# A change to a kernel

A Trainium2 kernel in Tile for eight cores. Each change is traced through the code before it is run; then its result is given, and at the end why.

## The inputs

From the reference program:

~~~python
kernel_name = 'mk_metaformer_d1_conv_nchw384_r4_bbacc4'
~~~

The reference program's inputs, by name, type and shape, before any split over the cores:

~~~text
x: bfloat16 [4, 96, 56, 56]
L0_conv_xl: bfloat16 [1]
L0_conv_qkv_w: bfloat16 [288, 96]
L0_conv_proj_w: bfloat16 [96, 96]
L0_conv_proj_b: bfloat16 [96]
L0_ffn_gate_w: bfloat16 [96, 4]
L0_ffn_gate_b: bfloat16 [4]
L0_ffn_w1: bfloat16 [4, 96, 384]
L0_ffn_b1: bfloat16 [4, 384]
L0_ffn_w2: bfloat16 [4, 384, 96]
L0_ffn_b2: bfloat16 [4, 96]
~~~

## The kernel

This version passes the check below.

~~~python
import numpy as np
import ml_dtypes
import concourse.bass as bass
import concourse.tile as tile
from concourse import mybir
from concourse.libnrt import PhysicalAddress, ArmIdentity
from concourse.replica_groups import get_dma_mask_from_physical
F32 = mybir.dt.float32
BF16 = mybir.dt.bfloat16
ALU = mybir.AluOpType
ACT = mybir.ActivationFunctionType
AX = mybir.AxisListType
C = 96
NT = 16
P = 128
NW = 49
WARM = (6, 1, 8, 2, 6, 0, 0, 4, 5, 0, 5, 3, 1, 2, 1, 0, (0, 2, 0), 0)
def input_shard_spec():
    return {"x": (("core_a", "core_b"), None, "hbm", None)}
def window0(i):
    return min(2 * (i % 4), 5)
def _consts():
    cols = {}
    parts = []
    off = 0
    def add(name, a):
        nonlocal off
        full = np.zeros((128, a.shape[1]), np.float32)
        full[: a.shape[0]] = a
        cols[name] = (off, off + a.shape[1], a.shape[0])
        off += a.shape[1]
        parts.append(full)
    add("c96", 96.0 * np.eye(96) - 1.0)
    add("ident", np.eye(128))
    add("ones", np.ones((128, 1)))
    cols["early"] = (0, off, 128)
    hd = np.arange(96) // 12
    add("hm", (hd[:, None] == np.arange(8)[None, :]).astype(np.float32))
    add("dg", (np.arange(52)[:, None] // 4 == np.arange(13)[None, :]).astype(np.float32))
    p = np.arange(P)
    mask, p7, vm = [], [], []
    for i in range(NT):
        w = 2 * (i % 4) + p // 64
        ok = (w < 7) & ((i < 12) | (p % 64 < 32))
        k = window0(i) + np.arange(12) % 4
        w = np.minimum(w, 6)[:, None]
        mask.append(np.where((k >= w) & (k <= w + 2), 0.0, -1e30))
        vm.append(ok[:, None].astype(np.float32))
        p7.append((ok[:, None] & (w == np.arange(7))) / 64.0)
    add("p7", np.concatenate(p7, 1))
    add("vm", np.concatenate(vm, 1))
    add("mask", np.concatenate(mask, 1))
    g = np.zeros((6, 9))
    g[1:6, 1:8] = 1
    add("ing", g.reshape(1, 54))
    return np.concatenate(parts, 1).astype(ml_dtypes.bfloat16), cols
def kernel(tc, ins, outs):
    nc = tc.nc
    out = outs[0]
    arr, cols = _consts()
    NCC = arr.shape[1]
    ctab = nc.inline_tensor(arr, name="consttab")
    x_d = ins["x"][0].rearrange("c h w -> c (h w)")
    by_logical = {ArmIdentity(q, n=128).logical: ArmIdentity(q, n=128).pa for q in range(128)}
    with tc.sbuf_pool(name="sb", bufs=1) as sb, tc.psum_pool(name="ps", bufs=1) as ps, (
        tc.manual_schedule(
            engines={
                mybir.EngineType.PE, mybir.EngineType.Activation, mybir.EngineType.DVE,
                mybir.EngineType.Pool,
            }
        )
    ):
        nc.scalar.preload_act_table_set("natural_log_exp_and_others")
        def bank(b, name, shape, dt=F32):
            return ps.tile(shape, dt, name=name, offset=2048 * b)
        def opened(recv):
            cm = tc.collective(
                replica_groups=[list(range(8))], shared_outs=[recv], sems=1,
                alternate_barrier_sems=True,
            )
            return cm, cm.__enter__()
        def swap(block, recv, pairs):
            cm, col = block
            (sem,) = col.sems
            for arm in tc.SwitchCoreId([mybir.EngineType.Pool], n=128):
                rank = arm.logical % 8
                peer = by_logical[arm.logical - rank + (rank ^ 1)]
                for to, of in pairs:
                    col.remote_dma(
                        to, of, remote_sem=sem, pid=peer.pnc, routing_id=peer.rid,
                        dma_engine_mask=get_dma_mask_from_physical(
                            arm.pa.phys, peer.phys
                        ),
                    )
                n = bin(get_dma_mask_from_physical(peer.phys, arm.pa.phys)).count("1")
                col.wait_inc(sem, n * len(pairs), acquire=[recv])
            cm.__exit__(None, None, None)
        sfr = sb.tile([C, 2, 7], F32, name="sfr")
        first_swap = opened(sfr[:])
        wz = sb.tile([128, 512], BF16, name="wz")
        nc.vector.memset(wz[:], 0.0)
        def warm(n, cols=512, b=7):
            w = bank(b, "warm", [128, 512])
            for _ in range(n):
                nc.tensor.matmul(
                    w[:, 0:cols], wz[:, 0:128], wz[:, 0:cols], start=True, stop=True
                )
        warm(6)
        XN = sb.tile([C, 1568], BF16, name="XN")
        cst = sb.tile([128, NCC], BF16, name="cst")
        ne = cols["early"][1]
        nc.sync.dma_start(out=XN[:, 0:784], in_=x_d[:, 0:784])
        nc.scalar.dma_start(out=XN[:, 784:], in_=x_d[:, 784:])
        nc.sync.dma_start(out=cst[:, :ne], in_=ctab[:, 0:ne])
        nc.scalar.dma_start(out=cst[:, ne:], in_=ctab[:, ne:])
        def cc(name, rows=None):
            a, b, r = cols[name]
            return cst[: (rows or r), a:b]
        qkvw = sb.tile([C, 3, C], BF16, name="qkvw")
        qv = ins["L0_conv_qkv_w"].rearrange("(h s d) c -> s h d c", s=3, d=12)
        pw = sb.tile([C, C], BF16, name="pw")
        gwt = sb.tile([C, 4], BF16, name="gwt")
        pbt = sb.tile([C, 1], BF16, name="pbt")
        gbt = sb.tile([128, 4], BF16, name="gbt")
        nc.sync.dma_start(out=gwt[:], in_=ins["L0_ffn_gate_w"][:, :])
        for s in range(3):
            nc.sync.dma_start(out=qkvw[:, s, :], in_=qv[s])
        nc.sync.dma_start(out=pw[:], in_=ins["L0_conv_proj_w"][:, :])
        nc.sync.dma_start(out=pbt[:], in_=ins["L0_conv_proj_b"].rearrange("(c o) -> c o", o=1))
        nc.sync.dma_start(
            out=gbt[:],
            in_=ins["L0_ffn_gate_b"].rearrange("(o e) -> o e", o=1).broadcast_to([128, 4]),
        )
        W1 = sb.tile([C + 1, 4, 384], BF16, name="W1")
        nc.sync.dma_start(out=W1[0:C], in_=ins["L0_ffn_w1"].rearrange("e d h -> d e h"))
        nc.sync.dma_start(
            out=W1[C : C + 1], in_=ins["L0_ffn_b1"].rearrange("(o e) h -> o e h", o=1)
        )
        W2 = sb.tile([128, 4, 3, C], BF16, name="W2")
        for e in range(4):
            nc.sync.dma_start(
                out=W2[:, e], in_=ins["L0_ffn_w2"][e].rearrange("(k p) d -> p k d", p=128)
            )
        B2 = sb.tile([65, C], BF16, name="B2")
        nc.gpsimd.memset(B2[:], 0.0)
        nc.sync.dma_start(
            out=B2[:52], in_=ins["L0_ffn_b2"][:, :].unsqueeze(0).broadcast_to([13, 4, C])
        )
        pid_sp = nc.sync.partition_id()
        pid_dve = nc.vector.partition_id()
        half = pid_dve % 2
        other = (pid_dve + 1) % 2
        def const(name, v):
            t = sb.tile([128, 1], F32, name=name)
            nc.vector.memset(t[:], v)
            return t
        eps1 = const("eps1", 1e-6)
        eps2 = const("eps2", 1e-5)
        sfp = sb.tile([C, 6, 9], BF16, name="sfp")
        nc.vector.memset(sfp[:], 0.0)
        XO = sb.tile([C, 1664], BF16, name="XO")
        AT = sb.tile([65, 1664], BF16, name="AT")
        sq2 = sb.tile([C, 1664], BF16, name="sq2")
        TT = sb.tile([C + 1, 1568], BF16, name="TT")
        nc.vector.memset(AT[:], 0.0)
        nc.gpsimd.memset(XO[:, 1568:], 0.0)
        xcs = sb.tile([P, NT, 128], BF16, name="xcs")
        xn = sb.tile([P, NT, 128], BF16, name="xn")
        sq1 = sb.tile([C, 2048], BF16, name="sq1")
        XT = sb.tile([C, 2048], BF16, name="XT")
        for t in (XT, sq1):
            nc.gpsimd.memset(
                t[:, 0:1536].rearrange("c (q y) -> c q y", y=512)[:, :, 448:512], 0.0
            )
            nc.gpsimd.memset(t[:, 1536:], 0.0)
        nc.gpsimd.memset(xcs[:, :, 96:128], 0.0)
        nc.gpsimd.memset(xn[:, :, 96:128], 0.0)
        ones = sb.tile([P, 128], BF16, name="ones")
        nc.gpsimd.memset(ones[:], 1.0)
        Sown = sb.tile([C, 7, 2, 7], F32, name="Sown")
        nc.gpsimd.memset(Sown[:], 0.0)
        Srec = sb.tile([C, 7, 2, 7], F32, name="Srec")
        nc.gpsimd.memset(Srec[:, 0:2], 0.0)
        igt = sb.tile([C, 105], BF16, name="igt")
        nc.gpsimd.memset(igt[:, 104:105], 1.0)
        Ad = sb.tile([P, 4 * 234], BF16, name="Ad")
        nc.gpsimd.memset(Ad[:], 0.0)
        nc.gpsimd.tensor_copy(igt[:, 0:96], cc("ident")[:C, :C])
        Wvm = sb.tile([C, 8, C], BF16, name="Wvm")
        nc.gpsimd.tensor_tensor(
            Wvm[:],
            qkvw[:, 2, :].unsqueeze(1).broadcast_to([C, 8, C]),
            cc("hm").unsqueeze(2).broadcast_to([C, 8, C]),
            ALU.mult,
        )
        qm = sb.tile([C, 9, 36], BF16, name="qm")
        aT = sb.tile([NW, 8, 6, 9], BF16, name="aT")
        po = sb.tile([65, 105], BF16, name="po")
        poc = sb.tile([65, C], BF16, name="poc")
        MT = sb.tile([65, 128], BF16, name="MT")
        GR = ((0, 448), (448, 896), (896, 1344), (1344, 1568))
        offs = (half * 1120, half * 224 + 448, other * 672 + 224, other * 1344)
        def windows(t, q):
            if q < 3:
                return t[:, 512 * q : 512 * q + 448]
            return t[:, 1536:1984].rearrange("c (w y) -> c w y", y=64)[:, :, 0:32]
        def by_window(ap):
            return ap.rearrange("c (r w k) -> c w r k", w=7, k=8)
        for q in range(4):
            a, b = GR[q]
            dst = windows(XT, q)
            nc.vector.tensor_copy(
                dst.rearrange("c (w r k) -> c w r k", w=7, k=8) if q < 3
                else dst.rearrange("c w (r k) -> c w r k", k=8),
                by_window(XN[:, bass.ds(offs[q], b - a)]),
            )
        rs = sb.tile([P, NT], F32, name="rs")
        lnv = sb.tile([P, NT], F32, name="lnv")
        prs = sb.tile([P, NT, 7], BF16, name="prs")
        pss = bank(5, "pss", [128, NT])
        def tiles(q):
            return range(4 * q, 4 * q + 4)
        def ssum(q):
            for i in tiles(q):
                nc.tensor.matmul(
                    pss[:, i : i + 1], sq1[:, i * P : i * P + P], cc("ones")[:C, :],
                    start=True, stop=True,
                )
        def chan(q):
            a, b = GR[q]
            pxc = bank(q % 3, "pxc", [C, 512])[:, 0 : b - a]
            if q == 3:
                pxc = pxc.rearrange("c (w y) -> c w y", w=7)
            nc.tensor.matmul(pxc, cc("c96", C), windows(XT, q), start=True, stop=True)
            nc.scalar.activation(windows(sq1, q), pxc, ACT.Square, scale=1.0 / 96.0)
        def toks(q):
            n = len(tiles(q))
            pxt = bank((3, 4, 6, 3)[q], "pxt", [128, 512])[:, 0 : 96 * n].rearrange(
                "p (t c) -> p t c", c=96
            )
            for t, i in enumerate(tiles(q)):
                nc.tensor.matmul(
                    pxt[:, t, :], XT[:, i * P : i * P + P], cc("c96", C),
                    start=True, stop=True,
                )
            dst = xcs[:, 4 * q : 4 * q + n, 0:96]
            if q == 2:
                nc.scalar.activation(dst, pxt, ACT.Copy, scale=1.0 / 96.0)
            else:
                nc.vector.tensor_scalar(dst, pxt, 1.0 / 96.0, None, ALU.mult)
        chan(0)
        chan(1)
        toks(0)
        chan(2)
        ssum(0)
        toks(1)
        chan(3)
        ssum(1)
        toks(2)
        toks(3)
        ssum(2)
        ssum(3)
        pgc = bank(1, "pgc", [C, 4])
        nc.tensor.matmul(pgc[:], cc("c96", C), gwt[:], start=True, stop=True)
        psw = bank(2, "psw", [C, 2, C])
        for s in range(2):
            nc.tensor.matmul(
                psw[:, s, :], qkvw[:, s, :], cc("ident")[:C, :C], start=True, stop=True
            )
        nc.scalar.activation(lnv[:], pss[:P], ACT.Ln, bias=eps1[:P], scale=1.0 / 96.0)
        nc.scalar.activation(rs[:], lnv[:], ACT.Exp, scale=-0.5)
        nc.scalar.copy(igt[:, 96:100], pgc[:])
        warm(WARM[0], 256)
        nc.vector.tensor_tensor(
            prs[:],
            cc("p7").rearrange("p (t k) -> p t k", k=7),
            rs[:].unsqueeze(2).broadcast_to([P, NT, 7]),
            ALU.mult,
        )
        nc.gpsimd.tensor_tensor(
            xn[:, 8:16, 0:96], xcs[:, 8:16, 0:96],
            rs[:, 8:16].unsqueeze(2).broadcast_to([P, 8, 96]), ALU.mult,
        )
        def normalize(t0, t1):
            for i in range(t0, t1):
                nc.scalar.activation(
                    xn[:, i, 0:96], xcs[:, i, 0:96], ACT.Copy, scale=rs[:, i : i + 1]
                )
        normalize(0, 3)
        psf = [bank((6, 0)[j], "psf", [128, 14]) for j in range(2)]
        for j, qs in enumerate(((3, 2), (1, 0))):
            for q in qs:
                for i in tiles(q):
                    nc.tensor.matmul(
                        psf[j][:, 7 * (q % 2) : 7 * (q % 2) + 7], xcs[:, i, :], prs[:, i, :],
                        start=(i in (12, 4)), stop=True, skip_group_check=True,
                    )
        sfs = sb.tile([C, 2, 7], F32, name="sfs")
        nc.vector.tensor_copy(sfs[:], psf[0][:C].rearrange("c (a b) -> c a b", b=7))
        swap(first_swap, sfr[:], [(sfr[:], sfs[:])])
        nc.scalar.copy(sfp[:, 1:3, 1:8], psf[1][:C].rearrange("c (a b) -> c a b", b=7))
        nc.vector.tensor_copy(sfp[:, 3, 1:8], sfs[:, 0, :])
        second_swap = opened(Srec[:, 2:7])
        normalize(3, 8)
        for t in (qm, aT, po, poc, MT):
            nc.gpsimd.memset(t[:], 0.0)
        nc.gpsimd.memset(sq2[:, 1568:], 0.0)
        nc.gpsimd.memset(TT[C : C + 1, :], 1.0)
        nc.vector.tensor_tensor(igt[:, 100:104], pgc[:], igt[:, 96:100], ALU.subtract)
        rss = sb.tile([P, NT], F32, name="rss")
        nc.vector.tensor_scalar(rss[:], rs[:], float(C) ** -0.5, None, ALU.mult)
        WV = sb.tile([C, 8, 105], BF16, name="WV")
        warm(WARM[1], 256)
        NE = 105
        E = sb.tile([P, NT, 12], F32, name="E")
        sm = sb.tile([P, NT], F32, name="sm")
        rsum = sb.tile([P, NT], F32, name="rsum")
        mx = sb.tile([P, NT], F32, name="mx")
        d = sb.tile([P, NT, 12], F32, name="d")
        HG = ((0, 8), (8, 16))
        def masks(g):
            t0, t1 = HG[g]
            pl = bank(3 + g, "pl", [128, 512])[:, 0 : 12 * (t1 - t0)]
            nc.tensor.matmul(
                pl, cc("ident")[:P, :], cc("mask")[:, 12 * t0 : 12 * t1],
                start=True, stop=True, skip_group_check=True,
            )
            return pl
        def logits(g, pl):
            t0, t1 = HG[g]
            pl3 = pl.rearrange("p (t k) -> p t k", k=12)
            for i in range(t0, t1):
                q = i // 4
                nc.tensor.matmul(
                    pl3[:, i - t0, :],
                    XT[:, i * P : i * P + P],
                    sfp[:, q : q + 3, window0(i) : window0(i) + 4],
                    start=False, stop=True, skip_group_check=True,
                )
            return pl3[:P]
        pl1 = masks(1)
        pl0 = logits(0, masks(0))
        psp = bank(0, "psp", [C, NE])
        nc.tensor.matmul(psp[:], pw[:], igt[:], start=True, stop=True)
        psb = bank(1, "psb", [1, NE])
        nc.tensor.matmul(psb[:], pbt[:], igt[:], start=True, stop=True)
        g0, g1 = (slice(a, b) for a, b in HG)
        nc.vector.tensor_reduce(mx[:, g0], pl0, AX.X, ALU.max)
        nc.vector.tensor_tensor(sfp[:, 4, 1:8], sfs[:, 1, :], sfr[:, 1, :], ALU.add)
        nc.vector.tensor_copy(sfp[:, 5, 1:8], sfr[:, 0, :])
        warm(WARM[9], 256)
        pl1 = logits(1, pl1)
        def b12(a):
            return a.unsqueeze(2).broadcast_to([P, a.shape[1], 12])
        def shift(gs, pl3):
            nc.vector.tensor_tensor(d[:, gs, :], pl3, b12(mx[:, gs]), ALU.subtract)
        def scale(gs):
            nc.vector.tensor_tensor(d[:, gs, :], d[:, gs, :], b12(rss[:, gs]), ALU.mult)
            nc.scalar.activation(E[:, gs, :], d[:, gs, :], ACT.Exp)
        band = Ad[:].rearrange("p (q y) -> p q y", y=234)[:, :, 0:224].rearrange(
            "p q (t k) -> p q t k", k=56
        )[:, :, :, 0:27].rearrange("p q t (r c) -> p q t r c", c=9)[:, :, :, :, 0:4]
        def norm_rows(q0, q1):
            for q in range(q0, q1):
                g = slice(4 * q, 4 * q + 4)
                nc.vector.tensor_tensor(
                    band[:, q],
                    E[:, g, :].rearrange("p t (r c) -> p t r c", c=4),
                    rsum[:, g].unsqueeze(2).unsqueeze(3).broadcast_to([P, 4, 3, 4]),
                    ALU.mult,
                )
        pSA = bank(5, "pSA", [128, 2, 64])
        def sums(t0, t1):
            for v in range(2):
                for i in range(t0, t1):
                    q, t = i // 4, i % 4
                    st = window0(i)
                    one = (
                        ones[:] if q < 3 and t < 3
                        else cc("vm")[:, i : i + 1].broadcast_to([P, 128])
                    )
                    nc.tensor.matmul(
                        pSA[:, v, 9 * q : 9 * q + 27].rearrange("p (r c) -> p r c", c=9)[
                            :, :, st : st + 4
                        ],
                        xn[:, i, :] if v == 0 else one,
                        band[:, q, t],
                        start=(i == 0 and v == 0), stop=True, skip_group_check=True,
                    )
        shift(g0, pl0)
        scale(g0)
        nc.vector.tensor_reduce(mx[:, g1], pl1, AX.X, ALU.max)
        wT = sb.tile([C, 2, C], BF16, name="wT")
        nc.scalar.copy(wT[:], psw[:])
        pT = sb.tile([C, NE], BF16, name="pT")
        nc.scalar.copy(pT[:], psp[:])
        pbe = sb.tile([1, NE], BF16, name="pbe")
        nc.scalar.copy(pbe[:], psb[:])
        warm(WARM[2], 256)
        pwvs = []
        for g in range(2):
            pwv = bank((2, 0)[g], "pwv", [C, 4, NE])
            for h in range(4):
                nc.tensor.matmul(
                    pwv[:, h, :], Wvm[:, 4 * g + h, :], pT[:], start=True, stop=True
                )
            pwvs.append(pwv)
        warm(WARM[15], 256)
        shift(g1, pl1)
        nc.vector.tensor_reduce(sm[:, g0], E[:, g0, :], AX.X, ALU.add)
        scale(g1)
        nc.vector.reciprocal(rsum[:, g0], sm[:, g0])
        norm_rows(0, 2)
        sums(0, 8)
        nc.vector.tensor_reduce(sm[:, g1], E[:, g1, :], AX.X, ALU.add)
        nc.vector.reciprocal(rsum[:, g1], sm[:, g1])
        warm(WARM[14], 256)
        for q in (2, 3):
            norm_rows(q, q + 1)
            sums(4 * q, 4 * q + 4)
        for g in range(2):
            nc.scalar.copy(WV[:, 4 * g : 4 * g + 4, :], pwvs[g][:])
        inner = (
            pSA[:C, :, 0:54].rearrange("c v (a b) -> c a v b", b=9)[:, 1:6, :, 1:8]
        )
        Ssend = sb.tile([C, 5, 2, 7], F32, name="Ssend")
        nc.vector.tensor_copy(Ssend[:, ::-1], inner)
        for (a, b), off in zip(GR, offs):
            nc.vector.tensor_copy(XO[:, a:b], XN[:, bass.ds(off, b - a)])
        swap(second_swap, Srec[:, 2:7], [(Srec[:, 2:7], Ssend[:])])
        nc.scalar.copy(Sown[:, 0:5, 0, :], inner[:, :, 0, :])
        nc.scalar.activation(Sown[:, 0:5, 1, :], inner[:, :, 1, :], ACT.Copy, bias=1e-12)
        B2blk = sb.tile([65, 13, C], BF16, name="B2blk")
        nc.gpsimd.tensor_tensor(
            B2blk[:],
            B2[:].unsqueeze(1).broadcast_to([65, 13, C]),
            cc("dg", 65).unsqueeze(2).broadcast_to([65, 13, C]),
            ALU.mult,
        )
        for g in range(2):
            ptr = bank((6, 0)[g], "ptr", [54, 1024], BF16)
            for t in range(8):
                i = 8 * g + t
                lo = 225 * (i // 4) + 56 * (i % 4) - window0(i)
                nc.tensor.transpose(
                    ptr[:, t * P : t * P + P], Ad[:, lo : lo + 54], cc("ident")
                )
            for q in (2 * g, 2 * g + 1):
                rows = 4 if q == 3 else 8
                nc.scalar.copy(
                    by_window(AT[:54, GR[q][0] : GR[q][1]]),
                    ptr[:, 512 * (q % 2) : 512 * (q % 2) + 448].rearrange(
                        "k (w r c) -> k w r c", w=7, c=8
                    )[:, :, 0:rows, :],
                )
        warm(WARM[4], 256)
        St = sb.tile([C, 7, 2, 7], F32, name="St")
        nc.vector.tensor_tensor(St[:], Sown[:], Srec[:], ALU.add)
        ra = sb.tile([C, 7, 7], F32, name="ra")
        nc.vector.reciprocal(ra[:], St[:, :, 1, :])
        sft = sb.tile([C, 7, 7], BF16, name="sft")
        nc.vector.tensor_tensor(sft[:], St[:, :, 0, :], ra[:], ALU.mult)
        sfl = sft[:].rearrange("c a b -> c (a b)")
        pq = bank(1, "pq", [C, 35])
        pk = bank(2, "pk", [C, NW])
        nc.tensor.matmul(pq[:], wT[:, 0, :], sfl[:, 0:35], start=True, stop=True)
        nc.tensor.matmul(pk[:], wT[:, 1, :], sfl, start=True, stop=True)
        HGR = ((0, 3), (3, 6), (6, 8))
        for h0, h1 in HGR:
            nc.vector.scalar_tensor_tensor(
                qm[:, h0:h1, 0:35],
                pq[:].unsqueeze(1).broadcast_to([C, h1 - h0, 35]),
                12.0 ** -0.5,
                cc("hm")[:, h0:h1].unsqueeze(2).broadcast_to([C, h1 - h0, 35]),
                ALU.mult, ALU.mult,
            )
        kb = sb.tile([C, NW], BF16, name="kb")
        nc.scalar.copy(kb[:], pk[:])
        VP8 = sb.tile([NW, 8, NE], BF16, name="VP8")
        def values(g):
            pvp = bank((3, 4)[g], "pvp", [NW, 4, NE])
            nc.tensor.matmul(
                pvp[:].rearrange("n h o -> n (h o)"), sfl,
                WV[:, 4 * g : 4 * g + 4, :].rearrange("c h o -> c (h o)"),
                start=True, stop=True,
            )
            return pvp
        G = 108
        pvps = [values(0)]
        plg = []
        for i in range(3):
            plg.append(bank((5, 7, 1)[i], f"plg{i}", [G, NW]))
            nc.tensor.matmul(
                plg[i][:], qm[:, 3 * i : 3 * i + 3, :].rearrange("c a b -> c (a b)"), kb[:],
                start=True, stop=True, skip_group_check=True,
            )
        pvps.append(values(1))
        warm(WARM[17], 256, 6)
        NTK = 13
        LCH = ((0, 512), (512, 1024), (1024, 1536), (1536, 1568))
        CH = ((0, 512), (512, 1024), (1024, 1344), (1344, 1568))
        TL = [(128 * t, 128) for t in range(10)] + [(1280, 64), (1344, 128), (1472, 96)]
        CT = ((0, 4), (4, 8), (8, 11), (11, 13))
        L = [bank(k, f"L{k}", [C, 512]) for k in range(3)]
        sx = bank(6, "sx", [128, 512])
        pg = sx[:, 0:117].rearrange("p (t g) -> p t g", g=9)
        pxd = sx[:C, 128:160]
        pxs = [L[0][:], L[1][:], L[2][:], pxd]
        def rewarm(n):
            for _ in range(n):
                nc.tensor.matmul(
                    sx[:, 256:512], wz[:, 0:128], wz[:, 0:256], start=False, stop=True,
                    skip_group_check=True,
                )
        def spread_heads(i):
            n = (3, 3, 2)[i]
            src = pats[i][:].rearrange("n (h m) -> n h m", m=36)[:, 0:n, 0:35].rearrange(
                "n h (a b) -> n h a b", b=7
            )
            eng = nc.vector.tensor_copy if i < 2 else nc.scalar.copy
            eng(aT[:, 3 * i : 3 * i + n, 1:6, 1:8], src)
        amx = sb.tile([G, 3], F32, name="amx")
        ae = sb.tile([G, 3, NW], F32, name="ae")
        asm = sb.tile([G, 3], F32, name="asm")
        at = sb.tile([G, 3, NW], BF16, name="at")
        pats = []
        for i in range(3):
            nc.vector.tensor_reduce(amx[:, i : i + 1], plg[i][:], AX.X, ALU.max, negate=True)
            nc.scalar.activation(
                ae[:, i, :], plg[i][:], ACT.Exp, bias=amx[:, i : i + 1],
                accum_out=asm[:, i : i + 1],
            )
        for g in range(2):
            nc.scalar.copy(VP8[:, 4 * g : 4 * g + 4, :], pvps[g][:])
        for k in (0,):
            a, b = LCH[k]
            nc.tensor.matmul(pxs[k], cc("c96", C), XO[:, a:b], start=True, stop=False)
        for i in range(3):
            nc.vector.reciprocal(asm[:, i : i + 1], asm[:, i : i + 1])
            nc.vector.tensor_scalar(
                at[:, i, :], ae[:, i, :], asm[:, i : i + 1], None, ALU.mult
            )
            if i:
                spread_heads(i - 1)
            pats.append(bank((5, 7, 3)[i], "pat", [NW, G], BF16))
            nc.tensor.transpose(pats[i][:], at[:, i, :], cc("ident")[:G, :G])
            if i == 0:
                nc.tensor.matmul(
                    pxs[2], cc("c96", C), XO[:, 1024:1536], start=True, stop=False
                )
            if i == 1:
                for t, (a, n) in enumerate(TL):
                    nc.tensor.matmul(
                        pg[:, t, :], XO[:, a : a + 128], igt[:, 96:105],
                        start=(t == 0), stop=True, skip_group_check=True,
                    )
                nc.tensor.matmul(
                    pxd, cc("c96", C), XO[:, 1536:1568], start=False, stop=True,
                    skip_group_check=True,
                )
            rewarm(WARM[16][i])
        spread_heads(2)
        ppo = bank(4, "ppo", [54, NE])
        nc.tensor.matmul(ppo[:], cc("ing"), pbe[:], start=True, stop=False)
        for h in range(8):
            if h == 6:
                nc.tensor.matmul(
                    pxs[1], cc("c96", C), XO[:, 512:1024], start=True, stop=False
                )
                rewarm(WARM[6])
            nc.tensor.matmul(
                ppo[:], aT[:, h].rearrange("n a b -> n (a b)"), VP8[:, h, :],
                start=False, stop=(h == 7),
            )
        rewarm(WARM[7])
        nc.vector.tensor_scalar(
            poc[:54], ppo[:, 0:96], 96.0, ppo[:, 104:105], ALU.mult, ALU.subtract
        )
        nc.scalar.copy(po[:54], ppo[:])
        H = [sb.tile([128, 3, 512], BF16, name=f"h{j}") for j in range(3)]
        bigs = {}
        def hidden(i, k, e):
            a, b = CH[k]
            if k < 3:
                bigs[i] = big = bank(3 * (i % 2), "big", [128, 3, 512])
            else:
                bigs[i] = big = bank(2 * (i % 2), "bigs", [128, 4, 256])[:, 0:3]
            for j in range(3):
                nc.tensor.matmul(
                    big[:, j, 0 : b - a], W1[:, e, j * 128 : (j + 1) * 128], TT[:, a:b],
                    start=True, stop=True,
                )
        def first_half(i, k, e):
            n = CH[k][1] - CH[k][0]
            if i not in bigs:
                hidden(i, k, e)
            h = H[i % 3]
            j = 1 if i == 0 else 0
            nc.scalar.activation(h[:, j:, 0:n], bigs[i][:, j:, 0:n], ACT.Gelu)
            return h
        for k in (0, 1, 2):
            a, b = LCH[k]
            nc.tensor.matmul(pxs[k], poc[:], AT[:, a:b], start=False, stop=True)
        nc.tensor.matmul(
            pxd, poc[:], AT[:, 1536:1568], start=False, stop=True, skip_group_check=True
        )
        for t, (a, n) in enumerate(TL):
            nc.tensor.matmul(
                pg[:, t, :], AT[:, a : a + 128], po[:, 96:105],
                start=False, stop=True, skip_group_check=True,
            )
        x2c = sb.tile([C, 1568], BF16, name="x2c")
        def center(k):
            a, b = LCH[k]
            nc.vector.tensor_scalar(x2c[:, a:b], pxs[k], 1.0 / 96.0, None, ALU.mult)
        ln2 = sb.tile([128, NTK], F32, name="ln2")
        rsb = sb.tile([128, NTK], BF16, name="rsb")
        rsn = sb.tile([128, NTK], F32, name="rsn")
        px5 = bank(5, "px5", [128, 512])
        pssa = bank(7, "pssa", [128, 4])
        pssb = px5[:, 0:9]
        def square(k):
            a, b = LCH[k]
            nc.scalar.activation(sq2[:, a:b], pxs[k], ACT.Square, scale=1.0 / 96.0)
        def var(t0, t1, dst):
            for t in range(t0, t1):
                a = TL[t][0]
                nc.tensor.matmul(
                    dst[:, t - t0 : t - t0 + 1], sq2[:, a : a + 128], cc("ones")[:C, :],
                    start=True, stop=True,
                )
        def rln(t0, t1, src):
            nc.scalar.activation(
                ln2[:, t0:t1], src, ACT.Ln, bias=eps2[:], scale=1.0 / 96.0
            )
        def rexp(t0, t1):
            nc.scalar.activation(rsb[:, t0:t1], ln2[:, t0:t1], ACT.Exp, scale=-0.5)
        def spread(k):
            la, lb = LCH[k]
            for t, (a, n) in enumerate(TL):
                lo, hi = max(a, la), min(a + n, lb)
                if lo < hi:
                    nc.tensor.matmul(
                        prb[k][:, lo - la : hi - la],
                        rsb[:, t : t + 1].broadcast_to([128, C]),
                        cc("ident")[:, lo - a : hi - a], start=True, stop=True,
                    )
        def t4(name):
            return sb.tile([128, NTK, 4], F32, name=name)
        def b14(a):
            return a.unsqueeze(2).broadcast_to([128, NTK, 4])
        def norm(k):
            a, b = LCH[k]
            nc.vector.tensor_tensor(TT[0:C, a:b], prb[k][:, : b - a], x2c[:, a:b], ALU.mult)
        square(0)
        center(1)
        var(0, 4, pssa)
        square(2)
        nc.vector.tensor_tensor(sq2[:, 512:1024], x2c[:, 512:1024], x2c[:, 512:1024], ALU.mult)
        rln(0, 4, pssa[:])
        square(3)
        rexp(0, 4)
        center(0)
        nc.scalar.activation(x2c[:, 1024:1536], pxs[2], ACT.Copy, scale=1.0 / 96.0)
        warm(WARM[10], 256, 3)
        prb = {k: bank((3, 7)[k], f"prb{k}", [C, 512]) for k in range(2)}
        prb[3] = px5[:C, 64:96]
        var(4, 13, pssb)
        spread(0)
        rln(4, 13, pssb)
        rexp(4, 13)
        nc.scalar.activation(rsn[:], ln2[:], ACT.Exp, scale=-0.5)
        nc.scalar.preload_act_table_set("gelu_and_others")
        norm(0)
        center(3)
        g0 = t4("g0")
        nc.vector.tensor_copy(g0[:], pg[:, :, 0:4])
        mean = sb.tile([128, NTK], F32, name="mean")
        nc.vector.tensor_scalar(mean[:], pg[:, :, 8], 1.0 / 96.0, None, ALU.mult)
        g1 = t4("g1")
        nc.vector.tensor_tensor(g1[:], pg[:, :, 4:8], g0[:], ALU.add)
        warm(WARM[8], 256, 4)
        hidden(0, 0, 0)
        spread(1)
        spread(3)
        warm(WARM[12], 256, 6)
        hidden(1, 0, 1)
        warm(WARM[13], 256, 6)
        nc.vector.scalar_tensor_tensor(
            g1[:], g1[:], 1.0 / 96.0, b14(rsn[:]), ALU.mult, ALU.mult
        )
        nc.vector.tensor_tensor(
            g1[:], g1[:], gbt[:].unsqueeze(1).broadcast_to([128, NTK, 4]), ALU.add
        )
        gm = sb.tile([128, NTK], F32, name="gm")
        nc.vector.tensor_reduce(gm[:], g1[:], AX.X, ALU.max)
        nc.vector.tensor_tensor(g1[:], g1[:], b14(gm[:]), ALU.subtract)
        th = t4("th")
        nc.scalar.activation(H[0][:, 0:1, :], bigs[0][:, 0:1, :], ACT.Gelu)
        nc.scalar.activation(th[:], g1[:], ACT.Tanh, scale=0.5)
        g2 = t4("g2")
        gm2 = sb.tile([128, NTK], F32, name="gm2")
        nc.vector.tensor_scalar(g2[:], g1[:], 0.0, -1e30, ALU.is_ge, ALU.mult)
        nc.vector.tensor_tensor(g2[:], g2[:], g1[:], ALU.add)
        rd = t4("rd")
        nc.vector.tensor_scalar(rd[:], th[:], -1.0, 1.0, ALU.mult, ALU.add)
        nc.vector.tensor_reduce(gm2[:], g2[:], AX.X, ALU.max)
        nc.vector.reciprocal(rd[:], rd[:])
        g3 = t4("g3")
        nc.vector.tensor_tensor(g3[:], g1[:], b14(gm2[:]), ALU.is_ge)
        ge = t4("ge")
        nc.vector.scalar_tensor_tensor(ge[:], th[:], 1.0, rd[:], ALU.add, ALU.mult)
        gz = sb.tile([128, NTK], F32, name="gz")
        nc.vector.tensor_reduce(gz[:], ge[:], AX.X, ALU.add)
        nc.vector.tensor_tensor(g2[:], g3[:], ge[:], ALU.mult)
        gs2 = sb.tile([128, NTK], F32, name="gs2")
        nc.vector.tensor_reduce(gs2[:], g2[:], AX.X, ALU.add)
        nc.vector.scalar_tensor_tensor(gs2[:], gz[:], 1e-9, gs2[:], ALU.mult, ALU.add)
        nc.vector.reciprocal(gs2[:], gs2[:])
        M = t4("M")
        nc.vector.tensor_tensor(M[:], g2[:], b14(gs2[:]), ALU.mult)
        Mb = sb.tile([128, NTK, 4], BF16, name="Mb")
        norm(1)
        norm(3)
        nc.vector.tensor_copy(Mb[:], M[:])
        L0 = [sb.tile([C, 4, b - a], BF16, name=f"land{g}") for g, (a, b) in enumerate(CH[:3])]
        L1 = [sb.tile([C, 4, 448], BF16, name=f"back{g}") for g in range(3)]
        LM = sb.tile([C, 4, 448], BF16, name="middle")
        def staged(k):
            return L0[k][:, 0, :] if k < 3 else LM[:, 0, 0:224]
        pieces = (
            ((0, 448, 0, 0), (448, 512, 1, 0)),
            ((0, 384, 1, 64), (384, 512, 2, 0)),
            ((0, 320, 2, 128),),
            ((0, 128, 3, 224), (128, 224, 3, 352)),
        )
        small = [1]
        def sbank(name, shape, dt=F32):
            small[0] ^= 1
            return bank(6 + small[0], name, shape, dt)
        def gate_bias():
            pmt = bank(7, "pmt", [52, 128], BF16)
            nc.tensor.transpose(pmt[:], Mb[:].rearrange("p t e -> p (t e)"), cc("ident"))
            nc.vector.tensor_copy(MT[:52], pmt[:])
        acc = {}
        def products(k, e, h, b=None):
            py = sbank("py", [128, 4, C]) if b is None else bank(b, "py", [128, 4, C])
            t0, t1 = CT[k]
            for t in range(t0, t1):
                c0 = TL[t][0] - CH[k][0]
                for j in range(3):
                    nc.tensor.matmul(
                        py[:, t - t0, :], h[:, j, c0 : c0 + 128], W2[:, e, j, :],
                        start=(j == 0), stop=(j == 2),
                    )
            return py
        def accumulate(k, e, py, last):
            if e == 0:
                acc[k] = (
                    sb.tile([128, 4, C], F32, name="acc", tag="acc", bufs=2),
                    sb.tile([128, 4, C], BF16, name="accb", tag="accb", bufs=2),
                )
            ac, acb = acc[k]
            t0, t1 = CT[k]
            for t in range(t0, t1):
                m = TL[t][1]
                u = t - t0
                gcol = M[:m, t, e : e + 1]
                prev = mean[:m, t : t + 1].broadcast_to([m, C]) if e == 0 else ac[:m, u, :]
                nc.vector.scalar_tensor_tensor(
                    (acb if last else ac)[:m, u, :], py[:m, u, :], gcol, prev,
                    ALU.mult, ALU.add,
                )
        def second_half(k, e, h, b=None):
            accumulate(k, e, products(k, e, h, b), e == 3)
        def back(pf, k, part, us=None):
            a = CH[k][0]
            t0, t1 = CT[k]
            for t in range(t0, t1):
                if us is not None and t - t0 not in us:
                    continue
                m = TL[t][1]
                c0 = TL[t][0] - a
                nc.tensor.matmul(
                    pf[:, c0 : c0 + m], part[:m, t - t0, :], cc("ident")[:m, :m],
                    start=False, stop=True, skip_group_check=True,
                )
        def biases(k, b=None):
            a = CH[k][0]
            pf = sbank("pf", [C, 512]) if b is None else bank(b, "pf", [C, 512])
            t0, t1 = CT[k]
            for t in range(t0, t1):
                m = TL[t][1]
                c0 = TL[t][0] - a
                nc.tensor.matmul(
                    pf[:, c0 : c0 + m], B2blk[:, t, :], MT[:, :m],
                    start=(t == t0), stop=True, skip_group_check=True,
                )
            return pf
        def emit(pf, k):
            a, b = CH[k]
            nc.vector.tensor_tensor(staged(k), pf[:, : b - a], x2c[:, a:b], ALU.add)
        def finish(k, b=None):
            pf = biases(k, b)
            back(pf, k, acc[k][1])
            emit(pf, k)
        steps = [(k, e) for k in range(4) for e in range(4)]
        hs = {}
        for i in range(12):
            hs[i] = first_half(i, *steps[i])
            if i == 4:
                py = products(0, 2, hs[2])
                gate_bias()
                accumulate(0, 2, py, False)
            elif i >= 2:
                second_half(*steps[i - 2], hs[i - 2])
            if i >= 3 and steps[i - 3][1] == 3:
                finish(steps[i - 3][0])
            if i == 5:
                prb[2] = sbank("prb2", [C, 512])
                spread(2)
                norm(2)
        hs[12] = first_half(12, 3, 0)
        second_half(2, 2, hs[10])
        hs[13] = first_half(13, 3, 1)
        second_half(2, 3, hs[11])
        hs[14] = first_half(14, 3, 2)
        second_half(3, 0, hs[12])
        hs[15] = first_half(15, 3, 3)
        finish(2, 4)
        pfs = []
        for u, t in enumerate(range(*CT[3])):
            pfs.append(bank((5, 1)[u], "pf", [C, 512]))
            nc.tensor.matmul(
                pfs[u][:, : TL[t][1]], B2blk[:, t, :], MT[:, : TL[t][1]],
                start=True, stop=True, skip_group_check=True,
            )
        accumulate(3, 1, products(3, 1, hs[13]), True)
        yb = sb.tile([128, 2, 2, C], BF16, name="yb")
        t0 = CT[3][0]
        ms = [TL[t][1] for t in range(*CT[3])]
        py = products(3, 2, hs[14])
        pyl = []
        for u, t in enumerate(range(*CT[3])):
            pyl.append(bank((0, 2)[u], "pyl", [128, C]))
            c0 = TL[t][0] - CH[3][0]
            for j in range(3):
                nc.tensor.matmul(
                    pyl[u][:], hs[15][:, j, c0 : c0 + 128], W2[:, 3, j, :],
                    start=(j == 0), stop=(j == 2),
                )
        def scaled(u, e, src):
            m = ms[u]
            nc.scalar.activation(
                yb[:m, e - 2, u, :], src[:m], ACT.Copy, scale=M[:m, t0 + u, e : e + 1]
            )
        scaled(0, 2, py[:, 0, :])
        scaled(0, 3, pyl[0])
        scaled(1, 2, py[:, 1, :])
        m = ms[1]
        nc.vector.tensor_scalar(
            yb[:m, 1, 1, :], pyl[1][:m], M[:m, t0 + 1, 3:4], None, ALU.mult
        )
        for u in range(2):
            t = t0 + u
            lo, m = TL[t]
            for part in (acc[3][1], yb[:, 0], yb[:, 1]):
                nc.tensor.matmul(
                    pfs[u][:, :m], part[:m, u, :], cc("ident")[:m, :m],
                    start=False, stop=True, skip_group_check=True,
                )
            c0 = lo - CH[3][0]
            nc.vector.tensor_tensor(
                staged(3)[:, c0 : c0 + m], pfs[u][:, :m], x2c[:, lo : lo + m], ALU.add
            )
        places = [t[:, 1:4] for t in L0] + [t[:] for t in L1]
        places += [LM[:, 0, 224:448], LM[:, 1:4, :]]
        def place(d, img, lo, n):
            t = L1[d] if d < 3 else LM
            return t[:, img, lo : lo + n]
        arrived = []
        for k in range(4):
            got = [L0[k][:, 1:4]] if k < 3 else [LM[:, 0, 224:448], LM[:, 1:4, :]]
            if k < 3:
                got += [L1[d][:, :, lo : lo + n1 - n0] for n0, n1, d, lo in pieces[k]]
            arrived.append(got)
        with tc.collective(
            replica_groups=[list(range(8))], shared_outs=places, sems=4
        ) as col:
            sems = col.sems
            for arm in tc.SwitchCoreId([mybir.EngineType.Pool], n=128):
                rank = arm.logical % 8
                first = arm.logical - rank
                dst = by_logical[first]
                img = rank // 2
                if rank == 0:
                    col.wait_entry_barrier(synchronizes=places)
                for k in range(4):
                    if rank == 0:
                        tot = sum(
                            bin(get_dma_mask_from_physical(
                                by_logical[first + q].phys, dst.phys)).count("1")
                            * (len(pieces[k]) if q % 2 or k == 3 else 1)
                            for q in range(1, 8)
                        )
                        col.wait_inc(sems[k], tot, acquire=arrived[k])
                        continue
                    mask = get_dma_mask_from_physical(arm.pa.phys, dst.phys)
                    if rank % 2:
                        moves = [
                            (place(d, img, lo, n1 - n0), staged(k)[:, n0:n1])
                            for n0, n1, d, lo in pieces[k]
                        ]
                    elif k < 3:
                        moves = [(L0[k][:, img, :], staged(k))]
                    else:
                        moves = [
                            (LM[:, img, n0:n1], staged(k)[:, n0:n1])
                            for n0, n1, _, _ in pieces[k]
                        ]
                    for to, of in moves:
                        col.remote_dma(
                            to, of, remote_sem=sems[k], pid=dst.pnc, routing_id=dst.rid,
                            dma_engine_mask=mask,
                        )
            o = out.rearrange("i c h w -> c i (h w)")
            def store(d, src):
                nc.sync.dma_start(
                    out=o[:, :, d : d + src.shape[2]], in_=src, cond=(pid_sp == 0)
                )
            store(0, L0[0][:])
            store(2688, L1[0][:])
            store(512, L0[1][:])
            store(2240, L1[1][:])
            store(1792, L1[2][:, :, 0:128])
            store(1024, L0[2][:])
            store(1920, L1[2][:, :, 128:448])
            store(1344, LM[:])
~~~

## The check

Each version is built for the chip and then run in the instruction-level simulator with its race detector on. The run must end, and the outputs must be finite and agree with the reference within bounds. A version can fail by a data race, a semaphore race, a deadlock, NaN or inf, wrong values, a read of memory that it has not written, or a refusal by the build. The simulator fills memory that was never written with NaN and refuses most reads of bytes that still belong to an earlier tile. Tile gives a tile its slot at its first write; tiles of one tag take their slots in the order in which the code first writes them, while other ready work may be reordered; a deadlock over slots is found when the kernel is built.

## Change 1, to the kernel above

~~~diff
--- before.py
+++ after.py
@@ -14,7 +14,7 @@
 NT = 16
 P = 128
 NW = 49
-WARM = (6, 1, 8, 2, 6, 0, 0, 4, 5, 0, 5, 3, 1, 2, 1, 0, (0, 2, 0), 0)
+WARM = (6, 1, 8, 2, 6, 2, 0, 3, 5, 0, 5, 3, 1, 2, 1, 0, (0, 0, 0), 0)
 def input_shard_spec():
     return {"x": (("core_a", "core_b"), None, "hbm", None)}
 def window0(i):
@@ -532,6 +532,7 @@
             )
         for g in range(2):
             nc.scalar.copy(VP8[:, 4 * g : 4 * g + 4, :], pvps[g][:])
+        rewarm(WARM[5])
         for k in (0,):
             a, b = LCH[k]
             nc.tensor.matmul(pxs[k], cc("c96", C), XO[:, a:b], start=True, stop=False)
@@ -563,15 +564,11 @@
         ppo = bank(4, "ppo", [54, NE])
         nc.tensor.matmul(ppo[:], cc("ing"), pbe[:], start=True, stop=False)
         for h in range(8):
-            if h == 6:
-                nc.tensor.matmul(
-                    pxs[1], cc("c96", C), XO[:, 512:1024], start=True, stop=False
-                )
-                rewarm(WARM[6])
             nc.tensor.matmul(
                 ppo[:], aT[:, h].rearrange("n a b -> n (a b)"), VP8[:, h, :],
                 start=False, stop=(h == 7),
             )
+        nc.tensor.matmul(pxs[1], cc("c96", C), XO[:, 512:1024], start=True, stop=False)
         rewarm(WARM[7])
         nc.vector.tensor_scalar(
             poc[:54], ppo[:, 0:96], 96.0, ppo[:, 104:105], ALU.mult, ALU.subtract
@@ -679,10 +676,11 @@
         nc.vector.tensor_scalar(mean[:], pg[:, :, 8], 1.0 / 96.0, None, ALU.mult)
         g1 = t4("g1")
         nc.vector.tensor_tensor(g1[:], pg[:, :, 4:8], g0[:], ALU.add)
+        norm(3)
         warm(WARM[8], 256, 4)
+        spread(3)
         hidden(0, 0, 0)
         spread(1)
-        spread(3)
         warm(WARM[12], 256, 6)
         hidden(1, 0, 1)
         warm(WARM[13], 256, 6)
@@ -721,7 +719,6 @@
         nc.vector.tensor_tensor(M[:], g2[:], b14(gs2[:]), ALU.mult)
         Mb = sb.tile([128, NTK, 4], BF16, name="Mb")
         norm(1)
-        norm(3)
         nc.vector.tensor_copy(Mb[:], M[:])
         L0 = [sb.tile([C, 4, b - a], BF16, name=f"land{g}") for g, (a, b) in enumerate(CH[:3])]
         L1 = [sb.tile([C, 4, 448], BF16, name=f"back{g}") for g in range(3)]
~~~

### Trace

1. The hunks in order.
   - `WARM`: entry 5 goes 0→2, entry 7 goes 4→3, and entry 16 goes (0,2,0)→(0,0,0).
   - `rewarm(WARM[5])` is added after the `VP8` copies. It makes PE writes to `sx[:, 256:512]`, bank 6.
   - The `pxs[1]` matmul (bank 1) moves from `h == 6` to after the `ppo` loop, and `rewarm(WARM[6])` goes.
   - `norm(3)` moves from after `norm(1)` to directly after the `g1` add. It reads `prb[3]` (bank 5) and `x2c`, and writes `TT[0:C, 1344..]` or `TT[0:C, 1536:1568]`, by `LCH`.
   - `spread(3)` moves ahead of `hidden(0, 0, 0)` but stays after the new place of `norm(3)`.

2. New `rewarm(2)`. Each trip multiplies zeros by zeros with `start=False` into bank 6, columns 256-511. It is now the first write of `sx`. Could it add onto old bytes of that bank? Earlier users in order are `pxt` of q=2, `psf[0]` and `ptr` of g=0. `psf[0]` has a matmul with `start=True` at i=12 over 128 output partitions. By the Trainium skill's PSUM page, that clears the bits of the whole bank in every quadrant written, so afterwards only columns 0-13 are set. The bf16 transposes of `ptr` clear bits and set none. Columns 256-511 are therefore clear, and the first trip overwrites with zero. The second adds zero to zero.

3. Does that rewarm disturb `pg` or `pxd`, which share bank 6? `pg` at t=0 has `start=True` and comes at i=1, later on PE. It clears the bank, t=1..12 then find clear bits and overwrite, and `pxd` with `start=False` overwrites columns 128-159. Nothing reads columns 256-511. `ptr` is read by the ScalarE copies into `AT`, issued earlier in the code; Tile's tracked dependency on the bank orders the new write after them. This place closes.

4. Moved `pxs[1]`. It writes bank 1 with `start=True, stop=False`; bank 1 formerly held `plg[2]`, whose readers (the reduce and the Exp for i=2) precede it in the code. `ppo` is in bank 4, so the groups do not share bits. The closing matmul `pxs[k], poc[:], AT[:, a:b]` for k=1 comes later on PE, still after the opening one. The same sum results. `rewarm(3)` in place of 4 touches only zeros in columns 256-511.

5. Moved `norm(3)`. With k=3, `a, b = LCH[3]` = (1536, 1568). The statement reads `prb[k][:, : b - a]`, which is `px5[:C, 64:96]`, 32 fp32 columns, bytes 256-383 of bank 5. The name exists, because `prb[3] = px5[:C, 64:96]` stands above. `x2c[:, 1536:1568]` is ready from `center(3)`, also above.

6. Who has written `px5` columns 64-95 by then? `var(4, 13, pssb)` writes `pssb = px5[:, 0:9]`, columns 0-8 only. `spread(0)` writes `prb[0]`, bank 3. The writer is `spread(3)`: t=12 has (1472, 96), so lo=1536, hi=1568, and its matmul goes to `prb[3][:, 0:32]`. In the new code it comes after `norm(3)` and after `warm(WARM[8], 256, 4)`. Before the change it stood above `norm(3)`.

7. Could scheduling put `spread(3)` first? The dependency is recorded in code order, so the DVE read precedes the PE write: a write-after-read edge, with PE waiting for DVE. No edge makes DVE wait for `spread(3)`. That also excludes a data race here, and no cycle arises, since `norm(3)` does not need PE work after it.

8. What do those bytes hold? Bank 5 held `pss` (16 columns), `pSA` (`[128, 2, 64]`, v=1 at columns 64-117), `plg0` (49 columns), then the first `pat` (108 bf16, 54 columns). Columns 64-95 last received `pSA` counts. Under `px5` they were never written, so the read meets an earlier tile's bytes, which the check refuses. Otherwise finite counts would scale `x2c` into `TT`, and nothing would rewrite those columns, since the later `norm(3)` is gone.

9. Forecast: the warm-up and `pxs[1]` changes close on bits and order. The moved `norm(3)` reads 32 columns before their only writer under that tile, on every schedule. It is met before any output comparison; wrong values would be the fallback. The expected failure is a read of unwritten or stale tile memory.

Verdict before the run: it reads memory that it has not written, or goes out of bounds (chance of passing: 3 in 100).

### Result

The version read memory that it had not written, or went out of bounds.

~~~text
concourse.bass_interp.WorkerFailure: Worker process crashed during simulation: 1 (exit code 1), 2 (exit code 1), 3 (exit code 1), 4 (exit code 1), 5 (exit code 1), 6 (exit code 1), 7 (exit code 1), 8 (exit code 1)
Worker 1 raised RuntimeError: Attempt to read data for psum tensor px5_1092 (id: 44) accessed memory that's potentially conflicting with
- pSA_602 (line 75, id: 21)
(The other workers' errors are in this exception's `raised`, and on stderr.)
~~~

## Trying a fix

Steps 6 to 8 found this: `px5_1092` in the message is `px5`, read through `prb[3]` by the moved `norm(3)`, and `pSA_602` is the older tile on bank 5. `norm(3)` must follow `spread(3)`; placing it directly behind keeps the early move.

~~~diff
--- before.py
+++ after.py
@@ -677,7 +677,7 @@
         g1 = t4("g1")
         nc.vector.tensor_tensor(g1[:], pg[:, :, 4:8], g0[:], ALU.add)
-        norm(3)
         warm(WARM[8], 256, 4)
         spread(3)
+        norm(3)
         hidden(0, 0, 0)
         spread(1)
~~~

`spread(3)` writes all 32 columns that `norm(3)` reads, so DVE now waits for PE. `hidden(1, 0, 1)` takes banks 3 to 5 later and waits for that read; nothing in `spread(3)` needs later DVE work, so no cycle arises. The moved `pxs[1]` and the earlier `rewarm` close on bank order and cleared bits. The remaining risk is a race or wrong value that the first stop hid. Chance of passing: 93 in 100.

The patched version passed the check.

The patched version passes, so with `norm(3)` directly behind `spread(3)` the simulator's refusal is gone; it was not run on a chip. The patch cures the fault, and the wait it adds, of `norm(3)` for `spread(3)`, is one that the data need. It gives up only the place of `norm(3)` above `warm(WARM[8], 256, 4)`; the read still stands well above `norm(1)`. The `rewarm` and `pxs[1]` hunks passed with it, but no run tested either alone.

## Why change 1 failed

The deciding rule is that most reads of bytes still belonging to an earlier tile are refused, this one among them; it comes from the check. Before the change, `spread(3)` stood above `norm(3)` in the code, so the vector read waited for its writer.

By the code, the result on a chip would be wrong too: tokens 1536-1567 of `TT` would be scaled by leftover bank contents instead of the inverse deviation (not run).

The trace in hindsight. Steps 5 to 8 decided it.

Step 8 is right that `pSA` wrote columns 64-95 last: its v=1 half fills columns 64-117, and `plg0` and the first `pat` stop below column 64. Its word "counts" is false: v=1 multiplies ones, or the 0/1 column `vm` where q or t is 3, by `band`, so the values are sums of softmax weights over tokens.

The patched version keeps the added `rewarm` and the moved `pxs[1]` matmul and passes, which settles the doubts of steps 2 to 4 in the simulator only.

To carry over. When a consumer of a PSUM slice is moved earlier, find every instruction that writes those columns under that tile's name and check that together they cover the read and still stand above it in code order.
